# A change to a kernel

A Trainium2 kernel in raw Bass. Each change is traced through the code before it is run; then its result is given, and at the end why.

## The inputs

From the reference program:

~~~python
kernel_name = 'mk_perceiver_d2_seqx_r2_9d626f'
~~~

The reference program's inputs, by name, type and shape:

~~~text
x: float32 [8, 64, 512]
ctx_1024: float32 [8, 1601, 512]
mask_BxS2_bk0: bool [8, 1601]
L0_xattn_wq: float32 [512, 512]
L0_xattn_bq: float32 [512]
L0_xattn_wk: float32 [512, 512]
L0_xattn_bk: float32 [512]
L0_xattn_wv: float32 [512, 512]
L0_xattn_bv: float32 [512]
L0_xattn_wo: float32 [512, 512]
L0_xattn_bo: float32 [512]
L0_attn_Wq: float32 [16, 32, 32]
L0_attn_Wp: float32 [512, 512]
L0_attn_bp: float32 [512]
L0_ffn_gate_w: float32 [64, 512]
L0_ffn_gate_bias: float32 [64]
L0_ffn_Wg: float32 [64, 352, 512]
L0_ffn_Wu: float32 [64, 352, 512]
L0_ffn_Wd: float32 [64, 512, 352]
L0_ffn_Sg: float32 [704, 512]
L0_ffn_Su: float32 [704, 512]
L0_ffn_Sd: float32 [512, 704]
L1_xattn_Wq: float32 [512, 512]
L1_xattn_bq: float32 [512]
L1_xattn_Wkv: float32 [512, 1024]
L1_xattn_bkv: float32 [1024]
L1_xattn_Wo: float32 [512, 512]
L1_xattn_bo: float32 [512]
L1_attn_Wq: float32 [512, 512]
L1_attn_Wk: float32 [512, 512]
L1_attn_Wv: float32 [512, 512]
L1_attn_Wo: float32 [512, 512]
L1_attn_bo: float32 [512]
L1_ffn_rhs: float32 [512, 512]
~~~

## The kernel

This version passes the check below. Parts that the changes do not touch are left out, as marked.

~~~python
from contextlib import ExitStack
import numpy as np
import concourse.bass as bass
from concourse import mybir
F32 = mybir.dt.float32
F32R = mybir.dt.float32r
BF16 = mybir.dt.bfloat16
I32 = mybir.dt.int32
U32 = mybir.dt.uint32
U8 = mybir.dt.uint8
ALU = mybir.AluOpType
ACT = mybir.ActivationFunctionType
AX = mybir.AxisListType
RMAX = bass.bass_isa.ReduceOp.max
P = 128
B, S1, D, S2 = 8, 64, 512, 1601
T = B * S1
NT = T // P
NC = D // P
H, HD = 16, 32
NP = H // 2
E, I, TOPK, NG, TG = 64, 352, 8, 8, 4
NE = E + 2
MAXT = (T * TOPK + E * (P - 1)) // P
# ... lines 25 to 29 left out
KC = [(0, 384), (384, 384), (768, 384), (1152, 449)]
KW = [384, 384, 384, 512]
KN = [384, 384, 384, 450]
KT_N = 13
# ... lines 34 to 39 left out
def perceiver(nc, a, out):
    acc = [nc.dram_tensor(f"moe_acc{i}", (T + P, D), F32, kind="Internal").ap() for i in range(2)]
    xrow = nc.dram_tensor("moe_rows", (T + P, D), F32, kind="Internal").ap()
    with ExitStack() as ctx:
# ... lines 44 to 48 left out
        xnT = sb("xnT", [P, NC, T])
# ... lines 50 to 75 left out
        with nc.sbuf_tensor("S", [P, S_N], F32) as S:
            pass
        S_r = sb("S_r", [P, S_N], F32R)
# ... lines 79 to 82 left out
        slot = [square(S, slot_at(i), NC) for i in range(4)]
        PS = ctx.enter_context(nc.psum_tensor("PS", [P, 8, 512], F32))
# ... lines 85 to 97 left out
        kT = m.view(NC, T)
# ... lines 99 to 101 left out
        ctx0 = m.view(NC, T)
# ... lines 103 to 178 left out
        vx = [m.view(KT_N, D // 2) for _ in range(2)]
# ... lines 180 to 182 left out
        def chunks(region, at):
            return [region[:, at + NC * k0:at + NC * (k0 + w)].rearrange("p (c k) -> p c k", c=NC)
                    for (k0, _), w in zip(KC, KW)]
        SP = KT_N * P
# ... lines 187 to 194 left out
        pTx = [[S[:, 14200 + i * 4 * P:14200 + (i + 1) * 4 * P].rearrange("p (a b) -> p a b", a=4)
# ... lines 196 to 212 left out
        lq = m.view(NC, T // 2).bitcast(BF16)
# ... lines 214 to 242 left out
        pads_set = sem("pads_set"); kx_made = sem("kx_made"); kh_ready = sem("kh_ready"); kl_ready = sem("kl_ready"); vx_made = sem("vx_made"); vx_ready = sem("vx_ready")
        q_taken = sem("q_taken"); qh_set = sem("qh_set"); ql_ready = sem("ql_ready"); sx_made = sem("sx_made"); sx_read = sem("sx_read"); sx_max = sem("sx_max")
        px_ready = sem("px_ready"); ptx_made = sem("ptx_made"); ptx_act = sem("ptx_act"); ptx_dve = sem("ptx_dve")
# ... lines 246 to 291 left out
        def turned_copy(eng, copy, n, t, bank):
            eng.wait_ge(xt_made, NT * n + t + 1)
            copy(xnT[:, :, tile(t)], PS[:, bank, :].rearrange("p (c k) -> p c k", c=NC)).then_inc(xT_ready, 1)
        def xt_copy(eng, copy, n, tiles):
            for t in tiles:
                turned_copy(eng, copy, n, t, t)
# ... lines 298 to 348 left out
        def p_times_v(pe, k, t):
            pe.wait_ge(pt_act, k + 1)
            for g in range(4):
                for par in range(2):
                    r = slice(64 * par, 64 * par + 64)
                    for dc in range(NC):
                        v0 = (4 * dc + g) * HD
                        last = nc.tensor.matmul(PS[HD * dc:HD * dc + HD, ZT_B + par, g * S1:(g + 1) * S1],
                                                v64[r, t, v0:v0 + HD],
# ... lines 358 to 372 left out
        def pt_copy(act, k):
# ... lines 374 to 376 left out
            nc.scalar.copy(pT64[k % 2].rearrange("p (a b) c -> p a (b c)", a=2),
                           PS[:, PT_B:PT_B + 2, :]).then_inc(pt_act, 1)
        def zt_copy(act, k, t):
            act.wait_ge(pv_made, k + 1)
            nc.scalar.copy(xnT[:, :, tile(t)].rearrange("p g (a q) -> p a g q", a=2),
# ... lines 382 to 407 left out
        def first_sync(sp):
            for c in range(NC):
                sp.dma_start(ctx0[:, c, :], a["ctx0"][:, c, :]).then_inc(ld_l0kv[c], 16)
                sp.dma_start(slot[1][:, c, :], a["l0_wk"][:, c, :]).then_inc(ld_l0kv[c], 16)
            sp.dma_start(bias_c[:, :, :], a["bias_c"]).then_inc(ld_bias, 16)
            sp.dma_start(x[:, :, :], a["x"]).then_inc(ld_x, 16)
            sp.dma_start(slot[0][:, :, :], a["l0_wq"]).then_inc(ld_l0q, 16)
            sp.dma_start(slot[2][:, :, :], a["l0_wv"]).then_inc(ld_l0v, 16)
            sp.dma_start(vbias[:, :], a["l0_bv"].to_broadcast([P, D])).then_inc(ld_vb0, 16)
            sp.dma_start(bias_r[:, :], a["l0_bo"].to_broadcast([P, D])).then_inc(ld_bo0, 16)
            sp.dma_start(slot[3][:, :, :], a["l0_wo"]).then_inc(ld_l0o, 16)
# ... lines 419 to 426 left out
            sp.dma_start(slot[1][:, :, :], a["l0a_wp"]).then_inc(ld_p, 16)
# ... lines 428 to 432 left out
            for i in range(2):
                sp.wait_ge(pj_made, NT * (2 - i))
                sp.dma_start(slot[1 + 2 * i][:, :, :], a["l1_wkv"][:, :, i * D:(i + 1) * D]).then_inc(ld_wkv, 16)
# ... lines 436 to 438 left out
            sp.dma_start(xrow[0:T, :].rearrange("(t p) d -> p t d", p=P), xn[:, :, :]).then_inc(rows_out, 16)
            sp.dma_start(xrow[T:T + P, :], zero512).then_inc(rows_out, 16)
            sp.dma_start(acc[0][T:T + P, :], zero512).then_inc(acc_out, 16)
            for t in range(NT + 1):
                sp.dma_start(acc[1][t * P:(t + 1) * P, :], zero512).then_inc(acc_out, 16)
        def first_pool(pool):
# ... lines 445 to 461 left out
            link(nc.gpsimd.iota(pad_row[:, :], [[0, 1]], base=T, channel_multiplier=1,
                                allow_small_or_imprecise_dtypes=True))
            link(nc.gpsimd.iota(tok_id[:, :], [[P, NT]], base=-T, channel_multiplier=1,
# ... lines 465 to 493 left out
        def first_pe(pe):
            for c in range(NC):
                pe.wait_ge(ld_l0kv[c], 32)
                for dc in range(NC):
                    last = nc.tensor.matmul(PS[:, dc, :], slot[1][:, c, dc * P:(dc + 1) * P], ctx0[:, c, :],
# ... lines 499 to 507 left out
            def queries(L, t):
# ... lines 509 to 512 left out
                if L == 0:
                    pe.wait_ge(ld_l0q, 16)
                    last = features_of_tile(slot[0], t, Q_B)
# ... lines 516 to 522 left out
            def values(L, t):
                if L == 0:
                    pe.wait_ge(ld_l0v, 16)
                    pe.wait_ge(k_ready, NC)
                    for c in range(NC):
                        last = nc.tensor.matmul(PS[:, V0_B[t], :], ctx0[:, c, tile(t)], slot[2][:, c, :],
# ... lines 529 to 546 left out
            def out_t(L, t):
# ... lines 548 to 550 left out
                out_of(pe, NT * L + t, t, slot[1] if L else slot[3])
# ... lines 552 to 626 left out
            def shared_in(k):
                t, hf = k // 2, k % 2
# ... lines 629 to 631 left out
                for gu in range(2):
                    for c in range(NC):
                        last = nc.tensor.matmul(PS[:, 2 + 2 * hf + gu, 0:I], xnT[:, c, t * P:(t + 1) * P],
                                                wgu[2 + hf][:, c, gu, :], start=(c == 0), stop=(c == NC - 1))
                    last.then_inc(sh_u if gu else sh_g, 1)
            def shared_out(k):
                t, hf = k // 2, k % 2
# ... lines 639 to 641 left out
                for j, (i0, n) in enumerate(IJ):
                    last = nc.tensor.transpose(PS[0:n, 6, j * P:(j + 1) * P], shid[hf][:, i0:i0 + n], ident[:, :])
                last.then_inc(sh_t, 1)
                pe.wait_ge(sh_ht, k + 1)
                if hf == 0 and t >= 2:
                    pe.wait_ge(sh_y, t - 1)
                for j, (i0, n) in enumerate(IJ):
                    last = nc.tensor.matmul(PS[:, SHY[t % 2], :], shT[0:n, j, :], wdn[2 + hf][0:n, j, :],
                                            start=(hf == 0 and j == 0), stop=(hf == 1 and j == 2))
# ... lines 651 to 690 left out
        def shared_ht(act, k):
# ... lines 692 to 694 left out
            nc.scalar.copy(shT[:, 0:2, :], PS[:, 6, 0:2 * P].rearrange("p (a b) -> p a b", a=2))
            nc.scalar.copy(shT[0:96, 2, :], PS[0:96, 6, 2 * P:3 * P]).then_inc(sh_ht, 1)
        def first_act(act):
# ... lines 698 to 702 left out
            def rows_c(n, t):
                turned_copy(act, nc.scalar.copy, n, t, T_B)
            def keys_c(t):
                act.wait_ge(q_made, NT + t + 1)
                nc.scalar.copy(kT[:, :, tile(t)], PS[:, Q_B, :].rearrange("p (c k) -> p c k", c=NC)
                               ).then_inc(k_ready, 1)
            def values_c(t):
                act.wait_ge(v_made, NT + t + 1)
                nc.scalar.copy(v64[:, t, :], PS[:, T_B, :]).then_inc(v_ready, 1)
# ... lines 712 to 762 left out
            def shared_silu(k):
                hf = k % 2
# ... lines 765 to 767 left out
                nc.scalar.activation(sgate[hf], PS[:, 2 + 2 * hf, 0:I], ACT.Silu).then_inc(sh_silu, 1)
            shared_silu(0)
            for k in range(1, 6):
                shared_silu(k)
                shared_ht(act, k - 1)
                if k == 2:
                    act.wait_ge(ld_wkv, 32)
                    for i in range(2):
                        nc.scalar.copy(wkv_hi[i], slot[1 + 2 * i][:, :, :]).then_inc(w_hi, 1)
# ... lines 777 to 782 left out
        def first_dve(dve):
# ... lines 784 to 872 left out
            def shared_mul(k):
                hf = k % 2
# ... lines 875 to 878 left out
                nc.vector.tensor_tensor(shid[hf], sgate[hf], PS[:, 3 + 2 * hf, 0:I], ALU.mult).then_inc(sh_h, 1)
# ... lines 880 to 934 left out
            for j in range(1, T // P):
# ... lines 936 to 939 left out
            link(nc.vector.tensor_tensor(base, cum, ntile, ALU.subtract))
            link(nc.vector.tensor_scalar(base, base, float(P), None, ALU.mult))
            link(nc.vector.tensor_tensor(slotm, PS[:, 0, 0:NT * E].rearrange("p (a b) -> p a b", a=NT),
                                         base.unsqueeze(1).to_broadcast([P, NT, E]), ALU.add))
            link(nc.vector.tensor_scalar(cmp64, cum, iotap[:, 0:1], None, ALU.is_le))
            link(nc.vector.tensor_reduce(eot[:, 0:1], cmp64, AX.X, ALU.add))
            nc.vector.tensor_scalar(eot[:, 0:1], eot[:, 0:1], float(E - 1), None, ALU.min).then_inc(eot_ready, 1)
            shared_mul(3)
            shared_add(0)
            link(nc.vector.tensor_tensor(eqt, eq, slotm.unsqueeze(2).to_broadcast([P, NT, 8, E]), ALU.mult))
            link(nc.vector.tensor_reduce(slk, eqtf, AX.X, ALU.add))
            link(nc.vector.tensor_scalar(sdiv, slk, 1.0 / P, -63.5 / P, ALU.mult, ALU.add))
            link(nc.vector.tensor_scalar(sdiv, sdiv, ROUND, None, ALU.add))
            link(nc.vector.tensor_scalar(sdiv, sdiv, -ROUND, None, ALU.add))
            link(nc.vector.scalar_tensor_tensor(out=smod, in0=sdiv, scalar=-float(P), in1=slk,
                                                op0=ALU.mult, op1=ALU.add))
            link(nc.vector.tensor_tensor(tokv.rearrange("p (a b) -> p a b", a=NT),
                                         tok_id[:, :].unsqueeze(2).to_broadcast([P, NT, 8]),
                                         smod.rearrange("p (a b) -> p a b", a=NT), ALU.subtract))
            dve.wait_ge(eot_made, 1)
            nc.vector.tensor_copy(eot_row[:, :], PS[0:1, 0, 0:P])
            link(nc.vector.tensor_scalar(wsum[:, 0:1], cum[:, E - 1:E], 1.0 / NBUF, 0.5 - 0.5 / NBUF,
                                         ALU.mult, ALU.add))
            link(nc.vector.tensor_scalar(wsum[:, 0:1], wsum[:, 0:1], ROUND, None, ALU.add))
            link(nc.vector.tensor_scalar(wsum[:, 0:1], wsum[:, 0:1], -ROUND - 2.0, None, ALU.add))
            nc.vector.tensor_copy(n_iter[:, :], wsum[0:1, 0:1]).then_inc(n_ready, 1)
            shared_mul(4)
            for t in range(NT):
                k8 = slice(8 * t, 8 * t + 8)
                if t >= 2:
                    dve.wait_ge(tab_made, t - 1)
                if t >= 1:
                    dve.wait_ge(ab_ready, t)
                nc.vector.tensor_tensor(oneA[t % 2], iota128.unsqueeze(1).to_broadcast([P, 8, P]),
                                        smod[:, k8].unsqueeze(2).to_broadcast([P, 8, P]), ALU.is_equal)
                link(nc.vector.tensor_tensor(eqB, iota128[:, 0:NCOL].unsqueeze(1).to_broadcast([P, 8, NCOL]),
                                             sdiv[:, k8].unsqueeze(2).to_broadcast([P, 8, NCOL]), ALU.is_equal))
                nc.vector.tensor_tensor(twoB[t % 2][:, :, 0, :], eqB,
                                        tokv[:, k8].unsqueeze(2).to_broadcast([P, 8, NCOL]), ALU.mult)
                nc.vector.tensor_tensor(twoB[t % 2][:, :, 1, :], eqB,
                                        wk[:, k8].unsqueeze(2).to_broadcast([P, 8, NCOL]),
                                        ALU.mult).then_inc(ab_ready, 1)
                if t == 1:
                    shared_mul(5)
                    shared_add(1)
            dve.wait_ge(tab_made, NT)
            nc.vector.tensor_scalar(idx_tab[:, :], PS[:, 0, TAB:TAB + NCOL], pad_row[:, 0:1], None, ALU.add)
            nc.vector.tensor_copy(w_tab[:, :], PS[:, 0, TAB + NCOL:TAB + 2 * NCOL]).then_inc(tables, 1)
            weights_low(0, 0)
            shared_mul(6)
            shared_mul(7)
            shared_add(2)
            shared_add(3)
        def iterations(eng):
            eng.wait_ge(n_ready, 1)
            return eng.value_load(n_iter[0:1, 0:1], min_val=T * TOPK // P // NBUF - 2, max_val=NCOL // NBUF - 2) + 2
        def tile_before(r, k):
            return (r, k - 1) if k else (r - 1, NBUF - 1)
        def tile_after(r, k):
            return (r, k + 1) if k < NBUF - 1 else (r + 1, 0)
        def scatters_before(r, k):
# ... lines 1001 to 1018 stand in the diff
        KTS = [[kt for kt in range(KT_N) if kt // 4 == tg] for tg in range(4)]
        rows = lambda kt: min(P, S2 - kt * P)
        plan = lambda b, dc: PRE_MADE if isinstance(b, int) and b < 0 else MADE[dc]
        group_of = lambda b, dc, w: AT[dc] + plan(b, dc).index(w)
        bank_of = lambda b, dc, w: 6 + group_of(b, dc, w) % 2
        chunk_of = lambda w: w[1] if w[0] == "k" else min(w[1] // 3, 3)
        key_half = lambda b, dc: 4 * b + dc + 1
        value_unit = lambda b, dc: 2 * b + (2 if dc == 3 else 1)
        def xattn_sync(sp):
# ... lines 1028 to 1033 stand in the diff
            sp.wait_ge(mask_set, 1)
            sp.dma_start(mask8[:, :], a["mask"][1:2, :].to_broadcast([P, S2])).then_inc(mask_ld, 16)
            load_ctx(1, slice(1, 2))
            for b in range(2, B):
                sp.wait_ge(ld_l1q, 16)
                sp.wait_ge(mask_set, b)
                sp.dma_start(mask8[:, :], a["mask"][b:b + 1, :].to_broadcast([P, S2])).then_inc(mask_ld, 16)
                load_ctx(b, slice(b, b + 1))
            sp.wait_ge(vx_made, KT_N * 2 * B)
            for g in range(4):
                for odd in range(2):
                    r = slice(HD * (2 * odd + g // 2), HD * (2 * odd + g // 2 + 1))
                    sp.dma_start(slot[2][HD * g:HD * g + HD, odd::2, :], a["l1_wo"][r, g % 2::2, :]).then_inc(ld_l1o, 16)
            sp.dma_start(slot[3][:, :, :], a["l1a_wq"]).then_inc(ld_l1a, 16)
            sp.wait_ge(kx_made, 4 * 4 * B)
            sp.dma_start(slot[0][:, :, :], a["l1a_wk"]).then_inc(ld_l1a, 16)
            sp.dma_start(slot[1][:, :, :], a["l1a_wv"]).then_inc(ld_l1a, 16)
            sp.wait_ge(xb_ready, 2 * NT + 1)
            sp.wait_ge(xx_ready, NT)
            sp.dma_start(bias_r[:, :], a["l1a_bo"].to_broadcast([P, D])).then_inc(ld_boa1, 16)
            sp.dma_start(slot[2][:, :, :], a["l1a_wo"]).then_inc(ld_l1ao, 16)
        def rest(lo, raw, hi, s, sem_in, n):
            nc.gpsimd.wait_ge(sem_in, n)
            nc.gpsimd.tensor_tensor(lo, raw, hi.bitcast(F32), ALU.subtract).then_inc(s, 1)
        def ctx_rest(b, c):
            n = KC[c][1]
            rest(ctx_lo[c][:, :, 0:n], ctx_raw[c][:, :, 0:n], ctx_hi[c][:, :, 0:n], lo_ready, hi_ready, 4 * b + c + 1)
        def xattn_pool(pool):
            for v in (ctx_hi[3], ctx_lo[3]):
                nc.gpsimd.tensor_copy(v[:, :, KC[3][1]:], ident[:, P - (KW[3] - KC[3][1]):].unsqueeze(1)
                                      .to_broadcast([P, NC, KW[3] - KC[3][1]])).then_inc(pads_set, 1)
            nc.gpsimd.memset(qzero[:, :], 0.0).then_inc(pads_set, 1)
            ln_pool(pool, 3)
            def take_q(b, dc, bv):
                hi, lo = qb[dc % 2]
                nc.gpsimd.tensor_copy(qraw[:, :].unsqueeze(1) if not isinstance(bv, int) else qraw[:, :],
                                      qbd[:, dc, bv, :]).then_inc(q_taken, 1)
                pool.wait_ge(q_taken, 4 * b + dc + 1)
                nc.gpsimd.tensor_tensor(hi[:, :], qraw[:, :], qzero[:, :], ALU.add).then_inc(qh_set, 1)
                pool.wait_ge(qh_set, 4 * b + dc + 1)
                nc.gpsimd.tensor_tensor(lo[:, :], qraw[:, :], hi[:, :].bitcast(F32),
                                        ALU.subtract).then_inc(ql_ready, 1)
                pool.wait_ge(ql_ready, 4 * b + dc + 1)
            pool.wait_ge(pads_set, 3)
            pool.wait_ge(q_ready, 2 * NC + 1)
            take_q(0, 0, 0)
            pool.wait_ge(q_ready, 2 * NC + 2)
            take_q(0, 1, 0)
            pool.wait_ge(ld_bo1, 16)
            add_out_bias(pool, 3)
            for dc in (2, 3):
                pool.wait_ge(q_ready, 2 * NC + dc + 1)
                pool.wait_ge(sx_made, 8 * (dc - 1))
                take_q(0, dc, 0)
            for b in range(1, B):
                pool.wait_ge(q_ready, 3 * NC)
                pool.wait_ge(sx_made, 32 * b - 8)
                take_q(b, 0, b)
                for c in range(4):
                    ctx_rest(b, c)
                for dc in (1, 2, 3):
                    pool.wait_ge(sx_made, 32 * b + 8 * (dc - 1))
                    take_q(b, dc, b)
        def xattn_pe(pe):
            def group(b, dc, w):
# ... lines 1099 to 1101 left out
                if dc == 3 and need > max([-1] + [chunk_of(v) for v in made[:made.index(w)]]):
                    if made is not PRE_MADE:
                        pe.wait_ge(lo_ready, 4 * b + need + 2)
                    elif need:
# ... lines 1106 to 1108 left out
                if not (made is PRE_MADE and made.index(w) < 2):
                    if made is PRE_MADE:
                        b2, dc2, (kind2, i2) = b, dc, made[made.index(w) - 2]
                    elif b == 0 and at < 2:
                        b2, dc2, (kind2, i2) = -1, 3, PRE_MADE[at - 2]
                    else:
                        b2, (dc2, (kind2, i2)) = b if at >= 2 else b - 1, GROUPS[at - 2]
                    if kind2 == "k":
                        pe.wait_ge(kl_ready, 4 * key_half(b2, dc2) + i2 + 1)
                    else:
                        pe.wait_ge(vx_ready, KT_N * value_unit(b2, dc2) + i2 + 1)
                if kind == "k":
                    n = KN[i]
                    f0 = (dc + 1) % 4 * P
                    for cc in range(NC):
                        for w3, x3 in ((wkv_hi, ctx_hi), (wkv_lo, ctx_hi), (wkv_hi, ctx_lo)):
                            last = nc.tensor.matmul(PS[:, bank, 0:n], w3[0][:, cc, f0:f0 + P],
                                                    x3[i][:, cc, 0:n],
                                                    start=(cc == 0 and w3 is wkv_hi and x3 is ctx_hi),
                                                    stop=(cc == NC - 1 and x3 is ctx_lo))
                    last.then_inc(kx_made, 1)
                else:
                    f0, k0 = (0 if dc == 3 else 256), i * P - KC[need][0]
                    for cc in range(NC):
                        for w3, x3 in ((wkv_hi, ctx_hi), (wkv_hi, ctx_lo), (wkv_lo, ctx_hi)):
                            last = nc.tensor.matmul(PS[:, bank, 0:256], x3[need][:, cc, k0:k0 + P],
                                                    w3[1][:, cc, f0:f0 + 256],
                                                    start=(cc == 0 and w3 is wkv_hi and x3 is ctx_hi),
                                                    stop=(cc == NC - 1 and w3 is wkv_lo))
                    last.then_inc(vx_made, 1)
            def score(b, dc, c):
                h, n = key_half(b, dc), KN[c]
                if c == 0:
                    pe.wait_ge(ql_ready, h + 1)
                pe.wait_ge(kl_ready, 4 * h + c + 1)
                if not (isinstance(b, int) and b < 0 and c == 0):
                    pe.wait_ge(sx_read, 8 * h + 2 * c)
                (qh, ql), (kh_, kl_) = qb[(dc + 1) % 2], kh[c % 2]
                for q3, k3 in ((qh, kh_), (qh, kl_), (ql, kh_)):
                    for p in range(2):
                        r = 64 * p
                        last = nc.tensor.matmul(PS[:, p, 0:n], q3[r:r + 64, :], k3[r:r + 64, 0:n],
                                                start=(q3 is qh and k3 is kh_), stop=(q3 is ql))
                        if q3 is ql:
                            last.then_inc(sx_made, 1)
            def token(b, dc, w):
                if w[0] == "s":
                    score(b, dc, w[1])
                else:
                    group(b, dc, w)
            def turn_p(b, dc, p, tg):
                u = 4 * b + dc
                if tg == 0:
                    pe.wait_ge(px_ready, 2 * u + p + 1)
                if u or tg:
                    pe.wait_ge(ptx_dve if p else ptx_act, 4 * u + tg)
                for i, kt in enumerate(KTS[tg]):
                    n = rows(kt)
                    last = nc.tensor.transpose(PS[0:n, 2 + p, i * P:(i + 1) * P],
                                               sx[2 * (dc % 2) + p][:, kt * P:kt * P + n], ident[:, :])
                last.then_inc(ptx_made, 1)
            def pv(b, dc, tg):
                u, hf = 4 * b + dc, dc // 2
                pe.wait_ge(ptx_act, 4 * u + tg + 1)
                pe.wait_ge(ptx_dve, 4 * u + tg + 1)
# ... lines 1174 to 1180 stand in the diff
                        c0 = 128 * (dc % 2) + HD * g
                        last = nc.tensor.matmul(PS[HD * g:HD * g + HD, 4, 0:S1], vx[hf][0:n, kt, c0:c0 + HD],
                                                pTx[tg % 2][g // 2][0:n, i, S1 * (g % 2):S1 * (g % 2) + S1],
                                                start=(kt == 0), stop=(kt == KT_N - 1))
                if tg == 3:
                    last.then_inc(pvx_made, 1)
            def sums(b, dc):
                pe.wait_ge(spread_set, 4 * b + dc + 1)
                nc.tensor.matmul(PS[:, 5, 0:S1], spread[:, :], same_q[:, :], start=True, stop=True).then_inc(rx_made, 1)
            def project(t):
                if t == 0:
                    pe.wait_ge(vx_ready, KT_N * 2 * B)
                    pe.wait_ge(kl_ready, 4 * 4 * B)
                    pe.wait_ge(ld_l1o, 128)
                pe.wait_ge(zx_ready, min(8 * t + 9, 4 * B))
                if t >= 2:
                    pe.wait_ge(xx_ready, t - 1)
                for jh in range(4):
                    last = nc.tensor.matmul(PS[:, 6 + t % 2, :], xnT[:, jh, t * P:(t + 1) * P],
# ... lines 1200 to 1222 stand in the diff
            xt_pe(pe, 3)
            pe.wait_ge(ld_l1q, 16)
            q_pe(pe, wq1, 3, 2, bank=2)
            pe.wait_ge(pads_set, 3)
            for w in PRE[1]:
                token(-1, 3, w)
            for b in range(B - 1):
                for dc in range(4):
                    unit(b, dc)
            for dc in range(3):
                unit(B - 1, dc)
            unit(B - 1, 3, more=False)
            pe.wait_ge(zx_ready, 4 * B + 1)
            project(NT - 1)
        def ctx_high(b, c):
            nc.scalar.wait_ge(ctx_ld[c], 16 * (b + 1))
            n = KC[c][1]
            nc.scalar.copy(ctx_hi[c][:, :, 0:n], ctx_raw[c][:, :, 0:n]).then_inc(hi_ready, 1)
        def xattn_act(act):
            def key_high(b, dc, c):
                h, n = key_half(b, dc), KN[c]
                act.wait_ge(kx_made, 4 * h + c + 1)
                f = (dc + 1) % 4
                nc.scalar.activation(kh[c % 2][0][:, 0:n], PS[:, bank_of(b, dc, ("k", c)), 0:n], ACT.Identity,
                                     bias=bias_c[:, 3, f:f + 1]).then_inc(kh_ready, 1)
            def token(b, dc, w):
                if w[0] == "k":
                    key_high(b, dc, w[1])
            def ex(h, dc, p):
                act.wait_ge(sx_max, 2 * h + p + 1)
# ... lines 1253 to 1275 stand in the diff
            ctx_high(0, 2)
            ctx_high(0, 3)
            for w in PRE[0]:
                token(-1, 3, w)
            xt_copy(act, nc.scalar.copy, 3, (0, 2))
            for w in PRE[1]:
                token(-1, 3, w)
            for p in range(2):
                ex(0, 0, p)
            for b in range(B - 1):
                for dc in range(4):
                    unit(b, dc)
            for dc in range(3):
                unit(B - 1, dc)
            unit(B - 1, 3, more=False)
        def xattn_dve(dve):
            link = Chain(dve, dve_seq3)
            seq = dve_x
            def v_out(b, dc, i):
                n, hf = rows(i), 0 if dc == 3 else 1
                dve.wait_ge(vx_made, KT_N * value_unit(b, dc) + i + 1)
                nc.vector.tensor_tensor(vx[hf][0:n, i, :], PS[0:n, bank_of(b, dc, ("v", i)), 0:256],
                                        vbias[0:n, hf * 256:hf * 256 + 256], ALU.add).then_inc(vx_ready, 1)
            def key_low(b, dc, c):
                n, f = KN[c], (dc + 1) % 4
                hi, lo = kh[c % 2]
                dve.wait_ge(kh_ready, 4 * key_half(b, dc) + c + 1)
                nc.vector.scalar_tensor_tensor(out=lo[:, 0:n], in0=PS[:, bank_of(b, dc, ("k", c)), 0:n],
                                               scalar=bias_c[:, 3, f:f + 1], in1=hi[:, 0:n].bitcast(F32),
                                               op0=ALU.add, op1=ALU.subtract).then_inc(kl_ready, 1)
            def masked(b, dc, c):
                h, (k0, n) = key_half(b, dc), KC[c]
                for p in range(2):
                    made = count(dve, 8 * h + 2 * c + p + 1)
                    dve.wait_ge(ld_vb1, 16)
                    dve.wait_ge(sx_made, made)
                    nc.vector.tensor_tensor_reduce(out=sx[2 * ((dc + 1) % 2) + p][:, k0:k0 + n], in0=PS[:, p, 0:n],
                                                   in1=maskadd[:, k0:k0 + n], scale=1.0, scalar=-3e38, op0=ALU.add,
                                                   op1=ALU.max, accum_out=mx4[:, p, c:c + 1]).then_inc(sx_read, 1)
                if c == 3:
                    for p in range(2):
                        dve.wait_ge(sx_read, 8 * h + 7 + p)
                        nc.vector.tensor_reduce(nmx[:, p:p + 1], mx4[:, p, :], AX.X, ALU.max).then_inc(seq, 1)
                        dve.wait_ge(seq, 2 * h + p + 1)
                        nc.vector.tensor_scalar(nmx[:, p:p + 1], nmx[:, p:p + 1], -SC, None,
                                                ALU.mult).then_inc(sx_max, 1)
            def token(b, dc, w):
                {"k": key_low, "v": v_out, "s": masked}[w[0]](b, dc, w[1])
            def set_mask(b, c):
                k0, n = KC[c]
                dve.wait_ge(mask_ld, 16 * (b + 1))
                done, value = (mask_set, b + 1) if c == 3 else (mask_part, 3 * b + c + 1)
                nc.vector.tensor_scalar(maskadd[:, k0:k0 + n], mask8[:, k0:k0 + n], NEG, None,
                                        ALU.mult).then_inc(done, 1)
                dve.wait_ge(done, value)
            def project_out(t):
# ... lines 1332 to 1342 stand in the diff
                nc.vector.tensor_tensor(spread[:, :].rearrange("p (a m) -> p a m", a=2),
# ... lines 1344 to 1365 stand in the diff
            dve.wait_ge(seq_c, 1)
            for h in range(2):
                nc.vector.memset(own_head[S1 * h:S1 * h + S1, :, h, :], 1.0)
            nc.vector.tensor_tensor(same_q[:, :], ident[:, 0:S1], ident[:, S1:P], ALU.add).then_inc(zx_ready, 1)
            def first_rest(c, h):
                n, half = KC[c][1], slice(NC // 2 * h, NC // 2 * h + NC // 2)
                dve.wait_ge(hi_ready, c + 1)
                nc.vector.tensor_tensor(ctx_lo[c][:, half, 0:n], ctx_raw[c][:, half, 0:n],
                                        ctx_hi[c][:, half, 0:n].bitcast(F32), ALU.subtract).then_inc(lo0_ready, 1)
            def made(*which):
                for w in which:
                    token(-1, 3, w)
            def sums(t):
                return nc.vector.tensor_tensor(x[:, t, :], x[:, t, :], x_odd[:, t, :], ALU.add)
            def moments(t):
                return nc.vector.bn_stats(st[:, t, :], x[:, t, :])
            def scaled(t):
                nc.vector.tensor_scalar(xn[:, t, :], x[:, t, :], mv[:, t, 0:1], rstd[:, t:t + 1],
                                        ALU.subtract, ALU.mult).then_inc(xn_ready, 1)
            first_rest(1, 0)
            first_rest(1, 1)
            dve.wait_ge(ld_vb1, 16)
            made(("k", 0), ("v", 0), ("v", 1))
            first_rest(2, 0)
            first_rest(2, 1)
            made(("v", 2), ("k", 1))
            first_rest(3, 0)
            made(("v", 3))
            first_rest(3, 1)
            made(("v", 4))
            set_mask(0, 0)
            set_mask(0, 1)
            made(("v", 5))
            set_mask(0, 2)
            set_mask(0, 3)
            made(("v", 6))
            dve.wait_ge(acc_in, 32)
            sums(0)
            link(sums(1))
            made(("v", 7))
            sums(2)
            link(sums(3))
            made(("v", 8))
            moments(0)
            link(moments(1))
            made(("v", 9))
            moments(2)
            link(moments(3))
            made(("v", 10))
            for t in range(NT):
                last = nc.vector.bn_aggr(mv[:, t, :], st[:, t, :])
            link(last)
            nc.vector.tensor_scalar(rstd[:, :], mv[:, :, 1], EPS, None, ALU.add).then_inc(mv_ready, 1)
            dve.wait_ge(rstd_ready, MV[3] + 1)
            scaled(0)
            scaled(1)
            made(("v", 11))
            scaled(2)
            scaled(3)
            xt_copy(dve, nc.vector.tensor_copy, 3, (1, 3))
            q_dve(dve, 2, 2, bank=2)
            for w in PRE[1]:
                token(-1, 3, w)
            for b in range(B - 1):
                for dc in range(4):
                    unit(b, dc)
            for dc in range(3):
                unit(B - 1, dc)
            unit(B - 1, 3, more=False)
            project_out(NT - 1)
# ... lines 1436 to 1457 left out
        def last_pe(pe):
# ... lines 1459 to 1465 left out
            def queries(t):
# ... lines 1467 to 1469 left out
                features_of_tile(slot[3], t, Q_B).then_inc(q_made, 1)
            def keys(t):
                pe.wait_ge(xT_ready, 4 * NT + t + 1)
                pe.wait_ge(ld_l1a, 48)
                features_of_tile(slot[0], t, T_B).then_inc(k_made, 1)
            def values(t):
# ... lines 1476 to 1478 left out
                for c in range(NC):
                    last = nc.tensor.matmul(PS[:, O_B, :], xnT[:, c, tile(t)], slot[1][:, c, :],
# ... lines 1481 to 1491 left out
            def out_t(t):
                pe.wait_ge(ld_l1ao, 16)
                pe.wait_ge(v_ready, 2 * NT + min(NT, t + 3))
                out_of(pe, 2 * NT + t, t, slot[2])
# ... lines 1496 to 1553 left out
        def last_act(act):
            def rows_c(t):
                turned_copy(act, nc.scalar.copy, 4, t, T_B)
            def keys_c(t):
                act.wait_ge(k_made, NT + t + 1)
                nc.scalar.copy(kT[:, :, tile(t)], PS[:, T_B, :].rearrange("p (c k) -> p c k", c=NC)
                               ).then_inc(k_ready, 1)
            def values_c(t):
                act.wait_ge(v_made, 2 * NT + t + 1)
                nc.scalar.copy(v64[:, t, :], PS[:, O_B, :]).then_inc(v_ready, 1)
# ... lines 1564 to 1569 left out
            def ints_c(t):
                act.wait_ge(xt_made, 5 * NT + t + 1)
                nc.scalar.copy(lq[:, :, tile(t)], PS[:, T_B, :].rearrange("p (c k) -> p c k", c=NC)
# ... lines 1573 to 1684 left out
        def weights_high(r, k):
# ... lines 1686 to 1689 left out
            for h in range(2):
                c = slice(GU_HALF * h, GU_HALF * h + GU_HALF)
                nc.scalar.copy(wgu_hi[k % 2][:, c, :, :], wgu[k][:, c, :, :]).then_inc(wh_ready, 1)
# ... lines 1693 to 1699 left out
        with nc.Block() as block:
            @block.sync
            def _(sp):
                def load(r, k):
# ... lines 1704 to 1708 left out
                    elif k >= 2:
# ... lines 1710 to 1716 left out
                    elif k >= 2:
# ... lines 1718 to 1724 left out
                for k in range(NBUF):
                    load(0, k)
                    if k == NBUF - 1:
                        sp.wait_ge(sh_y, NT)
                        sp.dma_start(acc[0][0:T, :].rearrange("(t p) d -> p t d", p=P), x[:, :, :]).then_inc(acc_out, 16)
# ... lines 1730 to 1732 left out
                for c, (k0, w) in enumerate(KC):
                    if c == 3:
                        sp.wait_ge(u_made, NBUF * n - 1)
                    sp.dma_start(ctx_raw[c][:, :, 0:w], a["ctxT"][0, :, :, k0:k0 + w]).then_inc(ctx_ld[c], 16)
# ... lines 1737 to 1741 left out
                for i, dst in enumerate((x[:, :, :], x_odd)):
                    sp.dma_start(dst, acc[i][0:T, :].rearrange("(t p) d -> p t d", p=P)).then_inc(acc_in, 16)
# ... lines 1744 to 1746 left out
            def _(pool):
                def gather(r, k):
# ... lines 1749 to 1757 left out
                    pool.indirect_dma_start(out=xg[k], out_offset=None, in_=xrow,
                                            in_offset=bass.IndirectOffsetOnAxis(ap=gcol[:, k:k + 1], axis=0),
                                            bounds_check=T - 1, oob_is_err=False).then_inc(xg_loaded[k], 16)
                def scatter(r, k):
# ... lines 1762 to 1770 left out
                    pool.indirect_dma_start(out=acc[k % 2],
                                            out_offset=bass.IndirectOffsetOnAxis(ap=scol[:, k:k + 1], axis=0),
                                            in_=yrow[k], in_offset=None, bounds_check=T - 1, oob_is_err=False,
# ... lines 1774 to 1778 left out
                for i in range(2):
                    rest(wkv_lo[i], slot[1 + 2 * i], wkv_hi[i], w_lo, w_hi, i + 1)
# ... lines 1781 to 1795 left out
            def _(pe):
# ... lines 1797 to 1805 left out
                def gate_up(r, k, gu):
# ... lines 1807 to 1812 left out
                    elif gu:
# ... lines 1814 to 1839 left out
                def step(r, k, more=True):
# ... lines 1841 to 1844 left out
                    if more:
# ... lines 1846 to 1858 left out
                for k in range(NBUF):
                    step(n - 1, k, more=k < NBUF - 1)
# ... lines 1861 to 1865 left out
            def _(act):
                def rows_high(r, k):
# ... lines 1868 to 1871 left out
                    nc.scalar.copy(xgT_hi[k % 2].rearrange("p a b -> p (a b)"), PS[:, 4, :]).then_inc(xg_ready, 1)
# ... lines 1873 to 1918 left out
                ctx_high(0, 0)
                act.wait_ge(u_made, NBUF * n)
                ctx_high(0, 1)
# ... lines 1922 to 1975 left out
def kernel(**inputs):
# ... lines 1977 to 1980 left out
    col = lambda b: b.reshape(NC, P).T
# ... lines 1982 to 1987 left out
    laid = {
        "x": g["x"].reshape(NT, P, D).transpose(1, 0, 2),
        "ctx0": ctxT[:, :, :S1].reshape(B, NC, P, S1).transpose(2, 1, 0, 3).reshape(P, NC, T),
# ... lines 1991 to 1998 left out
        "l0a_wp": _heads64(g["L0_attn_Wp"].T), "l0a_bp": row(g["L0_attn_bp"]),
        "gate_w": _lin(g["L0_ffn_gate_w"].T), "gate_b": row(g["L0_ffn_gate_bias"]),
# ... lines 2001 to 2005 left out
        "l1a_wq": _lin(g["L1_attn_Wq"].T), "l1a_wk": _lin(g["L1_attn_Wk"].T), "l1a_wv": _lin(g["L1_attn_Wv"].T),
        "l1a_wo": _heads64(g["L1_attn_Wo"].T), "l1a_bo": row(g["L1_attn_bo"]),
# ... lines 2008 to 2017 left out
    y = nc.dram_tensor("out_0", (T, D), F32, kind="ExternalOutput").ap()
# ... lines 2019 to 2021 left out
~~~

## The check

Each version is built for the chip and then run in the instruction-level simulator with its race detector on. The run must end, and the outputs must be finite and agree with the reference within bounds. A version can fail by a data race, a semaphore race, a deadlock, NaN or inf, wrong values, a read of memory that it has not written, or a refusal by the build. The simulator fills memory that was never written with NaN and refuses most reads of bytes that still belong to an earlier tile. The race detector takes semaphore waits and drains, with what follows from them, as order. Queue order serves between TensorE's matmuls and transposes, except in the row-tile case below; on another engine it does not order a compute instruction's write after an earlier compute instruction's read, whatever the distance. It also counts as data races, when nothing orders them, two engines on one PSUM bank and 32-partition quadrant, reads included; two matmuls from different row tiles of one tiling mode into one bank and quadrant; and two Pool instructions in which different Q7 cores both read or both write the same 16 partitions, the cores being counted from each operand's start partition. A wait on an engine's compute instruction covers its earlier compute instructions. Most reads of SBUF or PSUM bytes last written under another tensor's name are refused, padding included.

## Change 1, to the kernel above

~~~diff
--- before.py
+++ after.py
@@ -1001,18 +1001,16 @@
             return NBUF // 2 * r + k // 2
         def column(r, k):
             return slice(NBUF * r + k, NBUF * r + k + 1) if isinstance(r, int) else bass.ds(NBUF * r + k, 1)
-        SLOTS = [
-            ("v0 k0", "k1 s0 v1", "k2 s1 v2", "k3 s2 v3 v4", "s3 v5 v6"),
-            ("v7 k0", "k1 s0 v8", "k2 s1 v9", "k3 s2 v10 v11", "s3 v12"),
-            ("k0 k1", "s0 k2", "s1 k3", "s2", "s3"),
-            ("v0 v1 k0 v2", "k1 s0 v3 v4", "k2 s1 v5 v6 v7", "k3 s2 v8 v9 v10", "s3 v11 v12"),
-        ]
+        SEQ = ["v0 k0 T0 k1 s0 v1 T1 k2 v2 s1 P0 P1 T2 z0 k3 s2 v3 v4 T3 v5 s3 P2 P3 v6",
+               "v7 k0 T0 k1 s0 v8 T1 k2 v9 s1 P0 P1 T2 z0 k3 s2 v10 T3 v11 s3 P2 P3",
+               "k0 k1 T0 s0 k2 T1 s1 P0 P1 T2 z0 k3 s2 T3 v12 s3 P2 P3",
+               "v0 v1 k0 v2 T0 k1 s0 v3 v4 T1 k2 v5 v6 v7 s1 P0 P1 T2 z0 k3 s2 v8 v9 v10 T3 v11 s3 P2 P3 v12"]
         PRE = ["k0 v0 v1 v2 k1 v3 v4 v5 v6 v7 v8 v9 v10 v11", "s0 k2 s1 k3 v12 s2 s3"]
         words = lambda text: [(w[0], int(w[1:])) for w in text.split()]
-        SLOTS = [[words(slot) for slot in unit] for unit in SLOTS]
-        PRE = [words(text) for text in PRE]
+        SEQ, PRE = [words(unit) for unit in SEQ], [words(text) for text in PRE]
+        TAIL = [w for w in SEQ[3] if w[0] in "TPz"]
         PRE_MADE = [w for part in PRE for w in part if w[0] != "s"]
-        MADE = [[w for slot in unit for w in slot if w[0] != "s"] for unit in SLOTS]
+        MADE = [[w for w in unit if w[0] in "kv"] for unit in SEQ]
         AT = [sum(len(q) for q in MADE[:dc]) for dc in range(4)]
         GROUPS = [(dc, w) for dc in range(4) for w in MADE[dc]]
         assert len(GROUPS) % 2 == 0 and len(PRE_MADE) == len(MADE[3])
@@ -1028,6 +1026,8 @@
             def load_ctx(b, bv):
                 for c, (k0, n) in enumerate(KC):
                     sp.wait_ge(kx_made, 4 * (4 * b - 1) + c + 1)
+                    if c == 3:
+                        sp.wait_ge(vx_made, 2 * KT_N * b)
                     sp.dma_start(ctx_raw[c][:, :, 0:n],
                                  a["ctxT"][bv, :, :, k0:k0 + n].rearrange("e p c k -> (e p) c k")
                                  ).then_inc(ctx_ld[c], 16)
@@ -1174,7 +1174,9 @@
                 if tg == 0:
                     pe.wait_ge(zx_ready, u + 1)
                     if dc % 2 == 0:
-                        pe.wait_ge(vx_ready, KT_N * (2 * b + hf + 1))
+                        pe.wait_ge(vx_ready, KT_N * (2 * b + hf + 1) - hf)
+                if tg == 3 and dc == 2:
+                    pe.wait_ge(vx_ready, KT_N * (2 * b + hf + 1))
                 for i, kt in enumerate(KTS[tg]):
                     n = rows(kt)
                     for g in range(4):
@@ -1200,23 +1202,18 @@
                                             slot[2][:, jh, :], start=(jh == 0), stop=(jh == 3))
                 last.then_inc(pj1_made, 1)
             def unit(b, dc, more=True):
-                share = SLOTS[dc] if more else [[]] * 5
-                for w in share[0]:
-                    token(b, dc, w)
-                for tg in range(4):
-                    if tg == 2:
-                        pv(b, dc, 0)
-                        pv(b, dc, 1)
-                    turn_p(b, dc, 0, tg)
-                    turn_p(b, dc, 1, tg)
-                    if tg == 3:
+                for w in SEQ[dc] if more else TAIL:
+                    if w[0] == "T":
+                        turn_p(b, dc, 0, w[1])
+                        turn_p(b, dc, 1, w[1])
+                        if not more and w[1] < 3:
+                            project(w[1])
+                    elif w[0] == "P":
+                        pv(b, dc, w[1])
+                    elif w[0] == "z":
                         sums(b, dc)
-                    for w in share[tg + 1]:
+                    else:
                         token(b, dc, w)
-                    if not more and tg < 3:
-                        project(tg)
-                pv(b, dc, 2)
-                pv(b, dc, 3)
             pe.wait_ge(w_lo, 2)
             for w in PRE[0]:
                 token(-1, 3, w)
@@ -1253,23 +1250,23 @@
                 v = sx[2 * (dc % 2) + p][:, 0:S2]
                 nc.scalar.activation(v, v, ACT.Exp, scale=SC, bias=nmx[:, p:p + 1],
                                      accum_out=rsx[:, p:p + 1]).then_inc(px_ready, 1)
+            def turned(u, tg):
+                n, w = (P, 4 * P) if tg < 3 else (rows(KT_N - 1), P)
+                act.wait_ge(ptx_made, 8 * u + 2 * tg + 1)
+                nc.scalar.copy(pTx[tg % 2][0][0:n, :, :].rearrange("p a b -> p (a b)")[:, 0:w],
+                               PS[0:n, 2, 0:w]).then_inc(ptx_act, 1)
             def unit(b, dc, more=True):
                 u = 4 * b + dc
-                share = SLOTS[dc] if more else [[]] * 5
                 fetch = dc == 2 and b < B - 1
-                for w in share[0]:
-                    token(b, dc, w)
-                for tg in range(4):
-                    n, w = (P, 4 * P) if tg < 3 else (rows(KT_N - 1), P)
-                    act.wait_ge(ptx_made, 8 * u + 2 * tg + 1)
-                    nc.scalar.copy(pTx[tg % 2][0][0:n, :, :].rearrange("p a b -> p (a b)")[:, 0:w],
-                                   PS[0:n, 2, 0:w]).then_inc(ptx_act, 1)
-                    if fetch and tg in (0, 3):
-                        ctx_high(b + 1, tg)
-                    for w in share[tg + 1]:
+                for w in SEQ[dc] if more else TAIL:
+                    if w[0] == "T":
+                        turned(u, w[1])
+                    else:
                         token(b, dc, w)
-                    if fetch and tg in (0, 1):
-                        ctx_high(b + 1, tg + 1)
+                    if fetch and w in (("T", 0), ("k", 2), ("T", 1)):
+                        ctx_high(b + 1, {("T", 0): 0, ("k", 2): 1, ("T", 1): 2}[w])
+                    if fetch and w == ("v", 12):
+                        ctx_high(b + 1, 3)
                 if more:
                     for p in range(2):
                         ex(u + 1, dc + 1, p)
@@ -1332,11 +1329,7 @@
                 dve.wait_ge(xb_ready, 2 * NT + 1)
                 dve.wait_ge(pj1_made, t + 1)
                 nc.vector.tensor_tensor(x[:, t, :], x[:, t, :], PS[:, 6 + t % 2, :], ALU.add).then_inc(xx_ready, 1)
-            def unit(b, dc, more=True):
-                u = 4 * b + dc
-                share = SLOTS[dc] if more else [[]] * 5
-                for w in share[0]:
-                    token(b, dc, w)
+            def divisors(u):
                 dve.wait_ge(px_ready, 2 * u + 2)
                 nc.vector.reciprocal(rix[:, :], rsx[:, :]).then_inc(rix_ready, 1)
                 dve.wait_ge(rix_ready, u + 1)
@@ -1344,22 +1337,33 @@
                                         own_head[:, :, :, :].rearrange("p a h d -> p a (h d)"),
                                         rix[:, :].unsqueeze(2).to_broadcast([P, 2, 2 * HD]),
                                         ALU.mult).then_inc(spread_set, 1)
-                for tg in range(4):
-                    n, w = (P, 4 * P) if tg < 3 else (rows(KT_N - 1), P)
-                    dve.wait_ge(ptx_made, 8 * u + 2 * tg + 2)
-                    nc.vector.tensor_copy(pTx[tg % 2][1][0:n, :, :].rearrange("p a b -> p (a b)")[:, 0:w],
-                                          PS[0:n, 3, 0:w]).then_inc(ptx_dve, 1)
-                    if more and dc == 3:
-                        set_mask(b + 1, tg)
-                    for w in share[tg + 1]:
-                        token(b, dc, w)
-                    if not more and tg < 3:
-                        project_out(tg)
+            def turned(u, tg):
+                n, w = (P, 4 * P) if tg < 3 else (rows(KT_N - 1), P)
+                dve.wait_ge(ptx_made, 8 * u + 2 * tg + 2)
+                nc.vector.tensor_copy(pTx[tg % 2][1][0:n, :, :].rearrange("p a b -> p (a b)")[:, 0:w],
+                                      PS[0:n, 3, 0:w]).then_inc(ptx_dve, 1)
+            def z_out(b, dc):
+                u = 4 * b + dc
                 dve.wait_ge(rx_made, u + 1)
                 dve.wait_ge(pvx_made, u + 1)
                 nc.vector.tensor_copy(zsum[:, :], PS[:, 5, 0:S1]).then_inc(zs_ready, 1)
                 dve.wait_ge(zs_ready, u + 1)
                 nc.vector.tensor_tensor(xnT[:, dc, tokens(b)], PS[:, 4, 0:S1], zsum[:, :], ALU.mult).then_inc(zx_ready, 1)
+            def unit(b, dc, more=True):
+                u = 4 * b + dc
+                for w in SEQ[dc] if more else TAIL:
+                    if w == ("T", 0):
+                        divisors(u)
+                    if w[0] == "T":
+                        turned(u, w[1])
+                        if more and dc == 3:
+                            set_mask(b + 1, w[1])
+                        if not more and w[1] < 3:
+                            project_out(w[1])
+                    elif w == ("P", 3):
+                        z_out(b, dc)
+                    elif w[0] in "kvs":
+                        token(b, dc, w)
             def tokens(b):
                 return slice(S1 * b, S1 * b + S1) if isinstance(b, int) else bass.ds(S1 * b, S1)
             nc.vector.memset(own_head[:, :, :, :], 0.0).then_inc(seq_c, 1)
~~~

### Trace

1. The hunks in order.
 - Constants: `SLOTS` becomes `SEQ`, a token order per unit with T, P and z written in. `v12` of the second value half moves from unit 1 to unit 2. `TAIL` is new and `MADE` is refiltered.
 - `load_ctx`: chunk 3 gains a wait on `vx_made`.
 - `pv`: the `vx_ready` threshold is lowered by `hf`, and dc 2, tg 3 gains a full wait.
 - PE `unit`: walks `SEQ`/`TAIL` (banks 0 to 7).
 - ACT `unit`: `turned` is factored out (bank 2, `pTx[..][0]`), and the `ctx_high` points move.
 - DVE: `divisors`, `turned` and `z_out` are factored out; `z_out` sits at P3.

2. Group numbering. `MADE` lengths:
 - unit 0: v0 k0 k1 v1 k2 v2 k3 v3 v4 v5 v6 = 11
 - unit 1: v7 k0 k1 v8 k2 v9 k3 v10 v11 = 9
 - unit 2: k0 k1 k2 k3 v12 = 5
 - unit 3: 17

 `AT` = 0, 11, 20, 25 and the total is 42, which is even. `PRE_MADE` is 14 + k2 k3 v12 = 17, so both halves of the assert hold. For b = 0, at = 0, the predecessor is `PRE_MADE[-2]` = k3 with group 25 + 15 = 40, bank 6; group 0 is also bank 6. v12 of unit 2 is group 24, bank 6, and its predecessor is group 22 = k2, bank 6, guarded by `kl_ready`. Alternation and guards agree.

3. Does every v count match? Units 0 to 2 of batch b share `value_unit` 2b+1, and v0..v6, v7..v11, v12 still come in order. Entering batch b, `vx_made` is 13(2b+1); after v12 in unit 2 it is 26(b+1). At the end: 13 + 7·26 + 13 = 208 = `KT_N * 2 * B`. `kx_made` ends at 4 + 7·16 + 12 = 128. The SP loads and `project(0)` therefore get their thresholds, because unit (7,2) runs with `more=True` and still makes v12.

4. Can `pv` read a `vx` row before it is written? For dc 0 the threshold is 13(2b+1) − 0, which includes v12 of the preceding unit 3. For dc 2 it is 13(2b+2) − 1, so v0..v11 are ready. `KTS[3]` is only kt 12, so P0, P1 and P2 touch kt 0..11. P3 meets `if tg == 3 and dc == 2:` with 13(2b+2). On PE and DVE alike v12 precedes P3 in `SEQ[2]`, so that wait can be met. Unit 3 reads the same half later on the same queue.

5. Is the late v12 write to `vx[1]` kt 12 clear of old readers? The last reader is P3 of unit (b−1, 3). `v_out` waits on `vx_made` from v12's matmul, which is later on PE, so the earlier matmuls are covered. P0 and P1 of unit 2 name other columns.

6. v12 now reads `ctx_hi[3]` and `ctx_lo[3]` after k3. Could the fetch overwrite them? `ctx_high(b + 1, 3)` waits `ctx_ld[3]` ≥ 16(b+2). That load now waits `vx_made` ≥ 26(b+1), which is exactly v12 of batch b, as well as k3. Pool's `ctx_rest(b+1, 3)` follows `hi_ready`, hence ACT, hence v12. Chunks 0 to 2 are last read by k0 to k2 of unit 2, which the `kx_made` waits cover. The added wait closes this one.

7. ACT in unit 2 runs k0 k1 T0, fetch 0, k2, fetch 1, T1, fetch 2, T2, k3, T3, fetch 3. Fetch 0 needs PE's k0, fetch 1 k1, fetch 2 k2 (before T1 on PE), and fetch 3 v12 (after T3 on PE). PE's v12 needs only DVE's k2 and ACT's T3 is already behind ACT, so PE reaches it. The SP gate `mask_set` ≥ b comes from unit (b−2, 3). No wait points forward.

8. `kh[c % 2]`: k2 must follow s0 and k3 must follow s1 on PE.
 - unit 0: k1 s0 … k2 … s1 … k3
 - unit 1: likewise
 - unit 2: s0 k2 T1 s1 … k3
 - unit 3: s0 … k2 … s1 … k3

 ACT's `kx_made` wait therefore covers the score reads. Scores wait `kl_ready` and `sx_read`, both produced earlier in DVE's same order.

9. `pTx`: the T2 copies write `pTx[0]` after `ptx_made` from PE's T2, which follows P0 and P1 in all four strings and in TAIL. T3 follows P1. T0 and T1 of the next unit follow P2 and P3. Banks 2 and 3 are guarded by `ptx_act` and `ptx_dve` at 4u+tg in `turn_p`. These reuse chains hold.

10. Banks 4 and 5. P0 waits `zx_ready` u+1, that is, `z_out(u−1)`. `sums(u)` waits `spread_set` u+1, and DVE reaches `divisors(u)` only after `z_out(u−1)` has read bank 5. `spread` is rewritten after `rx_made` u was waited for. `zsum` is rewritten after `pvx_made`, which goes back through P0's `zx_ready`. `rsx` is rewritten by `ex` after `sx_max`, later on DVE than `divisors`. The Vector engine does not by itself make a same-engine dependency safe, by the Trainium skill's VectorE page, and the waits inside `divisors` and `z_out` remain.

11. The mask: in unit 3 `set_mask(b+1, tg)` follows T_tg, and s_tg comes after T_tg for tg 0..3, so each chunk is new before use. The old readers in unit 2 were waited for through `seq` in s3, and `set_mask` waits on its own increment.

12. Does DVE deadlock with `z_out` ahead of v6 or v12? PE's P3 needs T3's copies, already issued by ACT and DVE, and in unit 2 the v12 row, also earlier. P3 never needs v6. v6's own bank guard is v4. All three engines follow one common order, and each token waits only on earlier tokens; `ex` at the unit's end waits on s3.

13. The tail: T0 project0 T1 project1 P0 P1 T2 project2 z0 T3 P2 P3, against DVE's T0 out0 T1 out1 T2 out2 T3 z_out. project2 waits `xx_ready` 1 (out0) and `zx_ready` 25, while 32 is reached after unit 30. Banks 6 and 7 are released by `vx_ready` 208 and `kl_ready` 128. ACT's `token` does nothing on P and z, and DVE skips z and P0 to P2.

14. Names: `words` yields tuples, so the `("T", 0)` comparisons match. No printed line still uses `SLOTS`. Operands are the earlier ones. Lines 1099 to 1101 and 1106 to 1108 are left out but unchanged.

15. Weighing: no place was found open. The riskiest new access is v12 reading chunk 3 in unit 2, closed by `sp.wait_ge(vx_made, 2 * KT_N * b)`, with the split `vx_ready` wait next. The forecast is a pass.

Verdict before the run: it passes the check (chance of passing: 92 in 100).

### Result

The version passed the check. It also gave the right result on a Trainium2 chip.

## Why change 1 passed

A near version failed with a data race:

~~~text
RaceCondition: Single-core race (core 0)
WRITE(S) without proper synchronization with prior op READ(S_r) which is PE instruction #3840, but this WRITE is only synchronized with PE instructions through #3830. The current op is SDMA packets on HWDGE queue of SP (qSPDynamicHW) engines 0,1,2,3,4,5,6,7,8,9,10,11,12,13,14,15 (#123 on engine 0).
Prior Instruction I-3885 :  PE Matmult out=[dt.float32@PS_set+3072:[[4096, 128], [1, 256]]] in=[dt.float32r@S_r_set+20600:[[24440, 128], [1, 256]], dt.float32r@S_r_set+4992:[[24440, 128], [1, 128]]] start_tensor_calc=False stop_tensor_calc=False tile_size=(128, 128) tile_position=(0, 0) 
[cut]
~~~

From that version to this one:

~~~diff
--- before.py
+++ after.py
@@ -1027,4 +1027,6 @@
                 for c, (k0, n) in enumerate(KC):
                     sp.wait_ge(kx_made, 4 * (4 * b - 1) + c + 1)
+                    if c == 3:
+                        sp.wait_ge(vx_made, 2 * KT_N * b)
                     sp.dma_start(ctx_raw[c][:, :, 0:n],
                                  a["ctxT"][bv, :, :, k0:k0 + n].rearrange("e p c k -> (e p) c k")
@@ -1265,5 +1267,4 @@
                         ctx_high(b + 1, {("T", 0): 0, ("k", 2): 1, ("T", 1): 2}[w])
                     if fetch and w == ("v", 12):
-                        act.wait_ge(vx_made, KT_N * (2 * b + 2))
                         ctx_high(b + 1, 3)
                 if more:
~~~

The riskiest place is `v12`, now made in unit 2 after `k3`. Before the change, `"s3 v12"` stood in unit 1, so `k3`'s `kx_made` covered it when `load_ctx` reloaded chunk 3. Now `k3 s2 T3 v12` leaves it uncovered; `sp.wait_ge(vx_made, 2 * KT_N * b)` restores the order before the DMA.

The near version put its wait on ACT, before `ctx_high(b + 1, 3)`. That held back the copy into `ctx_hi[3]`, but not the SP DMA into `ctx_raw[3]`, which waited only for `k3`. In the message, PS+3072 is bank 6 (6 × 512), the bank of group 24, `v12`, with 256 columns as in the value matmul. After `k3` come 6 score matmuls and 2 transposes, so `v12`'s second matmul is the tenth: 3830 + 10 = 3840. It is `(wkv_hi, ctx_lo)`, and `start` and `stop` are both false there, as printed. The raw buffer therefore likely shares bytes with `ctx_lo[3]`; the layout is left out.

The deciding rule is the checker's: a wait on an engine's compute instruction covers its earlier compute instructions, not its later ones. Here ACT needs no wait of its own, because `ctx_ld[3]` follows the gated DMA.

The trace in hindsight. Step 6 decided the case: the DMA for batch b+1 waits for 26(b+1), exactly the `v12` of batch b. It argued through `ctx_high` and `ctx_rest` and did not ask whether the DMA's own destination overlaps `ctx_lo[3]`; the near message shows that overlap to be likely, and the same line closes it. Recounted: group lengths 11, 9, 5 and 17 sum to 42, `vx_made` ends at 208 and `kx_made` at 128. Step 14 named left-out lines 1099 to 1101 and 1106 to 1108 without guessing. The pass settles the order of steps 7, 12 and 13 in the simulator, and the chip run gave right results.

To carry over. When a reader of a buffer moves later on its queue, check that the wait before the DMA that refills the buffer, or bytes shared with it, counts that reader; a wait on a later consumer of the refill does not hold the DMA back.
